# A change to a kernel

A Trainium2 kernel in raw Bass. Each change is traced through the code before it is run; then its result is given, and at the end why.

## The inputs

From the reference program:

~~~python
kernel_name = 'mk_decoder_postln_d2_seqx_r8_d8f667'
~~~

The reference program's inputs, by name, type and shape:

~~~text
x: float32 [4, 512, 128]
ctx_1024: float32 [4, 77, 128]
mask_1x1xSxS2_ff0: float32 [1, 1, 512, 77]
L0_attn_w_Q: float32 [128, 128]
L0_attn_w_K: float32 [128, 128]
L0_attn_w_V: float32 [128, 128]
L0_xattn_wq: float32 [128, 128]
L0_xattn_wk: float32 [128, 128]
L0_xattn_wv: float32 [128, 128]
L0_xattn_wo: float32 [128, 128]
L0_ffn_W_fc: float32 [512, 128]
L0_ffn_W_proj: float32 [128, 512]
L1_attn_time_decay: float32 [128]
L1_attn_time_first: float32 [128]
L1_attn_time_mix_key: float32 [1, 1, 128]
L1_attn_time_mix_value: float32 [1, 1, 128]
L1_attn_time_mix_receptance: float32 [1, 1, 128]
L1_attn_w_key: float32 [128, 128]
L1_attn_w_value: float32 [128, 128]
L1_attn_w_receptance: float32 [128, 128]
L1_attn_w_output: float32 [128, 128]
L1_attn_rms_key: float32 [128]
L1_attn_rms_value: float32 [128]
L1_attn_rms_receptance: float32 [128]
L1_attn_rms_output: float32 [128]
L1_xattn_Wq: float32 [128, 128]
L1_xattn_bq: float32 [128]
L1_xattn_Wk: float32 [128, 128]
L1_xattn_bk: float32 [128]
L1_xattn_Wv: float32 [128, 128]
L1_xattn_bv: float32 [128]
L1_xattn_Wo: float32 [128, 128]
L1_xattn_bo: float32 [128]
L1_ffn_in_proj_w: float32 [384, 128]
L1_ffn_in_proj_b: float32 [384]
L1_ffn_out_w: float32 [128, 128]
L1_ffn_out_b: float32 [128]
L1_ffn_ln1_g: float32 [128]
L1_ffn_ln1_b: float32 [128]
L1_ffn_router_w: float32 [8, 128]
L1_ffn_router_b: float32 [8]
L1_ffn_w1: float32 [8, 128, 128]
L1_ffn_b1: float32 [8, 128]
L1_ffn_w2: float32 [8, 128, 128]
L1_ffn_b2: float32 [8, 128]
L1_ffn_ln2_g: float32 [128]
L1_ffn_ln2_b: float32 [128]
~~~

## The kernel

This version passes the check below. Parts that the changes do not touch are left out, as marked.

~~~python
from contextlib import ExitStack
import numpy as np
import concourse.bass as bass
from concourse import mybir
ALU = mybir.AluOpType
ACT = mybir.ActivationFunctionType
F32 = mybir.dt.float32
BF16 = mybir.dt.bfloat16
AX_X = mybir.AxisListType.X
P = 128
NB = 4
SEQ = 512
TB = SEQ // P
NT = NB * TB
NH = 16
HD = P // NH
CTX = 77
NCTX = NB * CTX
SCALE = HD ** -0.5
FC = 4
NE = 8
EPS = 1e-5
MAGIC = 1.5 * 2.0 ** 23
PENALTY = -1e30
NEG_LANES = 32
Q_PART = (0, 0, 1, 1, 0, 2)
K_PART = (0, 1, 0, 1, 2, 0)
SLOTS = len(Q_PART)
STACK = SLOTS * HD
AUG = STACK + 3
HALF = NH // 2
MATS = ["q0", "k0", "v0", "xq", "xk", "xv", "xo", "fc0", "fc1", "fc2", "fc3", "pj0", "pj1", "pj2", "pj3",
        "rk", "rv", "rr", "ro", "cq", "cqs", "ck", "cks", "cv", "co", "iq", "ik", "iv", "io"]
MATS += [f"w1_{e}" for e in range(NE)] + [f"w2_{e}" for e in range(NE)] + ["ident"]
ROWS = ["cv_b", "co_b", "iq_b", "ik_b", "iv_b", "io_b", "ln1_g", "ln1_b", "ln2_g", "ln2_b",
        "rms_k", "rms_v", "rms_r", "rms_o", "router_b"]
COLS = ["decay", "first", "mix_k", "mix_v", "mix_r", "cq_b", "cqs_b", "ck_b", "cks_b"]
COLS += [f"b1_{e}" for e in range(NE)]
LAYERS = 6
def transformer(nc, d, LAYERS=LAYERS):
    ctx = ExitStack()
    with ctx:
        def sb(name, shape, dt=F32):
            return ctx.enter_context(nc.sbuf_tensor(name, shape, dt))
# ... lines 45 to 62 left out
        ln_in = sb("ln_in", [P, 2, TB, P])
# ... lines 64 to 83 left out
        ps = ctx.enter_context(nc.psum_tensor("ps", [P, 8, 512], F32))
# ... lines 85 to 99 left out
        S = {n: ctx.enter_context(nc.semaphore("s_" + n)) for n in names}
        def mat(n):
            return mats[:, MATS.index(n), :]
        def row(n, tiles):
            return rows[:, ROWS.index(n):ROWS.index(n) + 1, :].to_broadcast([P, tiles, P])
        def col(n):
            return cols[:, COLS.index(n):COLS.index(n) + 1]
        def per_token(ap, width=P):
            return ap.unsqueeze(2).to_broadcast([P, ap.shape[1], width])
        def tiles(bank):
            return ps[:, bank, :].rearrange("p (t c) -> p t c", t=TB)
        VW = NH * (HD + 1)
        v_heads = v_aug[:, 0:NT * VW].rearrange("p (g h e) -> p g h e", g=NT, h=NH)
        def v_lhs(rows_, g, h):
            at = g * VW + h * (HD + 1)
            return v_aug[0:rows_, at:at + NEG_LANES]
        def stack(t, b, rows_, h, lo, hi):
            at = 64 * (b % 2)
            return t[at:at + rows_, b // 2, h, lo:hi]
# ... lines 119 to 143 left out
        def two(at):
            return r0[:, at:at + 2 * SEQ].rearrange("p (u q) -> p u q", u=2)
# ... lines 146 to 159 left out
        h_t = r0[:, 0:2048].rearrange("p (g c) -> p g c", g=NT)
        h_f = r0[:, 2048:4096].rearrange("p (b q) -> p b q", b=NB)
        c_f = r0[:, 4096:5120].rearrange("p (b q) -> p b q", b=2)
        rank = arena[:, 8192:8960].rearrange("p (i t e f) -> p i t e f", i=3, t=TB, e=NE)
# ... lines 164 to 174 left out
                if k in (16, 40):
                    yield ("proj", 2 if k == 16 else 3)
                while made < min(n_a, 2 * k + 46):
                    yield ("a", made)
                    made += 1
                    if made % (HALF * TB) == 0:
                        yield ("max", made // (HALF * TB) - 1)
                g, hh = k // 4, k % 4
                yield ("b", k)
                if hh == 1 and g > 0:
                    yield ("pv", g - 1)
                if hh == 2 and g > 0 and g % 2 == 0:
                    yield ("copy", g // 2 - 1)
                if hh == 3 and g > 0 and g % 2 == 0:
                    yield ("norm", g // 2 - 1)
                    if (g // 2) % 4 == 0:
                        yield ("ln_a", g // 8 - 1)
                if hh == 3 and g % 8 == 1 and g > 8:
                    yield ("ln_b", g // 8 - 1)
            g = NB * NH * 2 // 4
            yield ("pv", g - 1)
            yield ("copy", g // 2 - 1)
            yield ("norm", g // 2 - 1)
            yield ("ln_a", NB - 1)
            yield ("ln_b", NB - 1)
        def cross_attention():
            yield ("k", 0, 0)
            for b in range(NB):
                yield ("q", b, 0)
            for k in range(NT + 14):
                for kind, lag in (("pt", 5), ("s", 0), ("p", 1), ("pv", 6), ("norm", 7)):
                    if 0 <= k - lag < NT:
                        yield (kind, (k - lag) // TB, (k - lag) % TB)
                for kind, lag in (("at", 8), ("wo", 9), ("ln_b", 12)):
                    if 0 <= k - lag < NT and (k - lag) % TB == TB - 1:
                        yield (kind, (k - lag) // TB, 0)
        def rotated_attention():
            yield ("k", 0)
            for b in range(NB):
                yield ("q", b)
            made = 0
            for i in range(NB * NH // 2 + 8):
                while made < min(NT, i // 2 + 6):
                    yield ("a", made)
                    made += 1
                    if made % TB == 0:
                        yield ("max", made // TB - 1)
                if i < NB * NH // 2:
                    yield ("b", i)
                for kind, lag in (("pv", 2), ("copy", 3), ("norm", 4)):
                    if i >= lag and (i - lag) % 2 == 0 and (i - lag) // 2 < NT:
                        yield (kind, (i - lag) // 2)
                for kind, lag in (("at", 11), ("wo", 12), ("ln_b", 17), ("qkv", 18)):
                    if i >= lag and (i - lag) % (NH // 2) == 0 and (i - lag) // (NH // 2) < NB:
                        yield (kind, (i - lag) // (NH // 2))
            yield ("ln_b", NB - 1)
            yield ("qkv", NB - 1)
        def recurrent():
            slots, n = [], 0
            for s in range(4 * NB + 4):
                b, w = (s // 4, s % 4) if s % 4 < 3 else (s // 4 - 1, 3)
                there = 0 <= b < NB
                slots.append((n, b, w) if there else None)
                n += there
            for s in range(len(slots) + 6):
                b = (s - 5) // 4
                chain = s % 4 in (1, 2) and 0 <= b < NB
                for kind, lag in (("mix", 0), ("wkv", 1), ("lin", 3), ("quant", 2), ("rms", 0), ("wkv", 2),
                                  ("scale", 1), ("sums", 0), ("turned", 3), ("ln_b", 5)):
                    if kind == "wkv":
                        if chain:
                            yield (f"wkv{2 * (s % 4 - 1) + lag}", 0, b, 0)
                    elif 0 <= s - lag < len(slots) and slots[s - lag]:
                        if kind != "ln_b" or slots[s - lag][2] == 3:
                            yield (kind, *slots[s - lag])
        def unit(u):
            return u // 2, (u % 2) * HALF
        def last_layer():
            for kind, g in (("score", 0), ("score", 1), ("weigh", 0), ("score", 2), ("weigh", 1), ("turn", 0),
                            ("score", 3), ("out", 0), ("weigh", 2), ("turn", 1), ("out", 1), ("h", 0),
                            ("weigh", 3), ("prob", 0), ("pick", 0), ("turn", 2), ("h", 1)):
                yield (kind, g, 0)
            between = {(0, 1): [("prob", 1)], (0, 2): [("out", 2)], (0, 3): [("pick", 1), ("turn", 3)],
                       (0, 4): [("h", 2)], (0, 5): [("prob", 2), ("out", 3)],
                       (0, 7): [("pick", 2)], (1, 1): [("h", 3)], (1, 2): [("prob", 3)], (1, 4): [("pick", 3)]}
            for g in range(1, TB + 1):
                for e, kind in ((2, "sum1"), (4, "norm1"), (5, "sum2"), (7, "norm2")):
                    between[g, e] = between.get((g, e), []) + [(kind, g - 1)]
            for g in range(TB + 1):
                for e in range(1, NE):
                    if g < TB or e == 1:
                        yield ("expert", g, e)
                    for what in between.get((g, e), []):
                        yield (*what, 0)
        def norm_of(kind, b):
            return {"out": 5 * NB + b, "sum1": 5 * NB + TB + 2 * b, "sum2": 5 * NB + TB + 2 * b + 1}[kind]
        def group(g):
            return x_t[:, :, :].rearrange("p (b t) c -> p b t c", b=NB)[:, :, g, :]
        def final(b):
            return (LAYERS - 1) * NB + b if LAYERS < 6 else norm_of("sum2", b)
        N_SMALL = 13
        @block.sync
        def _(sp):
            sp.dma_start(x_f[:, :, :], d["x_f"]).then_inc(S["load_x"], 16)
            sp.dma_start(mats[:, 0:3, :], d["mats"][:, 0:3, :]).then_inc(S["load_x"], 16)
            sp.dma_start(cols[:, :], d["cols"]).then_inc(S["load_s"], 16)
            sp.dma_start(mats[:, len(MATS) - 1, :], d["mats"][:, len(MATS) - 1, :]).then_inc(S["load_s"], 16)
            sp.dma_start(ctx_f[:, :], d["ctx_f"]).then_inc(S["load_s"], 16)
            sp.dma_start(x_t[:, :, :], d["x_t"]).then_inc(S["load_s"], 16)
            sp.dma_start(mask[:, :, :], d["mask"]).then_inc(S["load_s"], 16)
            sp.dma_start(rope_q[:, :, :], d["rope_q"]).then_inc(S["load_s"], 16)
            sp.dma_start(rope_k[:, :, :], d["rope_k"]).then_inc(S["load_s"], 16)
            sp.dma_start(router[:, :], d["router"]).then_inc(S["load_s"], 16)
            sp.dma_start(b2[:, :], d["b2"]).then_inc(S["load_s"], 16)
            sp.dma_start(tri[:, :], d["tri"]).then_inc(S["load_s"], 16)
            sp.dma_start(iota[:, :], d["iota"]).then_inc(S["load_s"], 16)
            sp.dma_start(pen[:, :, :], d["pen"]).then_inc(S["load_s"], 16)
            sp.dma_start(rows[:, :, :], d["rows"].partition_broadcast(P)).then_inc(S["load_s"], 16)
            sp.dma_start(mats[:, 3:len(MATS) - 1, :], d["mats"][:, 3:len(MATS) - 1, :]).then_inc(S["load_w"], 16)
            def stacks(t, b, src, part_of):
                for s in range(SLOTS):
                    at = 64 * (b % 2) + s * HD
                    sp.dma_start(t[at:at + HD, b // 2, :, :], src[:, part_of[s], :])\
                      .then_inc(S[f"stack_dma{b}"], 16)
            sp.wait_ge(S["setup_dve"], 1)
            for kind, i in self_attention():
                if kind == "proj":
                    sp.wait_ge(S["q_lo"], i + 1)
                    stacks(q_st, i, parts[:, 2 * (i % 2)], Q_PART)
                    sp.wait_ge(S["k_lo"], i + 1)
                    stacks(k_st, i, parts[:, 2 * (i % 2) + 1], K_PART)
                elif kind == "max":
                    b, h0 = unit(i)
                    sp.wait_ge(S["m_lo"], i + 1)
                    for j in range(3):
                        at = 64 * (b % 2) + STACK + j
                        sp.dma_start(q_st[at:at + 1, b // 2, h0:h0 + HALF, :], max_p[:, i % 2, j, :])\
                          .then_inc(S[f"m_dma{i}"], 16)
            def cross_stack(n, t, b, width, part_of, columns):
                for s in range(SLOTS):
                    at = 64 * (b % 2) + s * HD
                    sp.dma_start(t[at:at + HD, b // 2, :, :], parts[:, n % 4, part_of[s], columns:columns + width])\
                      .then_inc(S[f"x_dma{n}"], 16)
            def cross():
                for kind, b, t in cross_attention():
                    if kind == "k":
                        sp.wait_ge(S["x_lo"], 1)
                        sp.wait_ge(S["st"], NB * NH * 2)
                        for c in range(NB):
                            cross_stack(0, kc_st, c, CTX, K_PART, c * CTX)
                    elif kind == "q":
                        sp.wait_ge(S["x_lo"], b + 2)
                        cross_stack(1 + b, q_st, b, SEQ, Q_PART, 0)
            def rotated():
                for kind, i in rotated_attention():
                    if kind == "k":
                        sp.wait_ge(S["x_lo"], 6)
                        for c in range(NB):
                            cross_stack(5, kr_st, c, CTX, K_PART, c * CTX)
                    elif kind == "q":
                        sp.wait_ge(S["x_lo"], 7 + i)
                        cross_stack(6 + i, q_st, i, SEQ, Q_PART, 0)
                    elif kind == "max":
                        sp.wait_ge(S["m_lo"], 2 * NB + i + 1)
                        for j in range(3):
                            at = 64 * (i % 2) + STACK + j
                            sp.dma_start(q_st[at:at + 1, i // 2, :, :], cm_p[:, i % 2, j, :])\
                              .then_inc(S[f"m_dma{i}"], 16)
# ... lines 343 to 357 left out
        def _(pe):
            readers = [[] for _ in range(8)]
            def take(bank, *by):
                for s, n in readers[bank]:
                    pe.wait_ge(S[s], n)
                readers[bank] = list(by)
                return ps[:, bank, :]
            def mm(out, lhs, rhs, start=True, stop=True, **k):
                return nc.tensor.matmul(out, lhs, rhs, start=start, stop=stop, **k)
            ident = mat("ident")
            def turn(out, src, n=TB):
                for t in range(n):
                    last = nc.tensor.transpose(out[:, t * P:(t + 1) * P], src[:, t, :], ident)
                return last
            def ln_b(n):
                pe.wait_ge(S["ln_x"], TB * (n + 1))
                out = take(7, ("ln_f", n + 1))
                b = n % NB
                turn(out, x_t[:, TB * b:TB * b + TB, :]).then_inc(S["ln_t"], 1)
            pe.wait_ge(S["load_x"], 32)
            for kind, i in self_attention():
# ... lines 379 to 431 left out
                elif kind == "norm":
                    pe.wait_ge(S["ot"], i + 1)
                    turn(take(7, ("attn", i + 1)), o_f[:, i % 2, :].rearrange("p (t c) -> p t c", t=TB))\
                        .then_inc(S["ott"], 1)
                elif kind == "ln_b":
                    ln_b(i)
            def cross_v(x):
                out = take(4, ("x_v", x + 1))
                for c in range(NB):
                    last = mm(out[0:CTX, c * P:(c + 1) * P], ctx_f[:, c * CTX:(c + 1) * CTX], mat("xc"[x] + "v"))
                last.then_inc(S["x_vraw"], 1)
            def cross():
                for kind, b, t in cross_attention():
# ... lines 445 to 479 left out
                    elif kind == "norm":
                        pe.wait_ge(S["x_ot"], n + 1)
                        turn(take(6, ("x_attn", n + 1)), o_f[:, n % 2, :].rearrange("p (t c) -> p t c", t=TB))\
                            .then_inc(S["x_ott"], 1)
                    elif kind == "at":
                        pe.wait_ge(S["x_attn"], 4 * (b + 1))
                        turn(take(6, ("x_af", b + 1)), d_t[:, TB * b:TB * b + TB, :]).then_inc(S["x_at"], 1)
                    elif kind == "wo":
                        pe.wait_ge(S["x_af"], b + 1)
# ... lines 489 to 494 left out
            def rotated():
                for kind, i in rotated_attention():
# ... lines 497 to 543 left out
                    elif kind == "norm":
                        pe.wait_ge(S["x_ot"], NT + i + 1)
                        turn(take(7, ("x_attn", NT + i + 1)), o_f[:, i % 2, :].rearrange("p (t c) -> p t c", t=TB))\
                            .then_inc(S["x_ott"], 1)
                    elif kind == "at":
                        pe.wait_ge(S["x_attn"], NT + TB * (i + 1))
                        turn(take(7, ("x_af", NB + i + 1)), d_t[:, TB * i:TB * i + TB, :]).then_inc(S["x_at"], 1)
                    elif kind == "wo":
                        pe.wait_ge(S["x_af"], NB + i + 1)
# ... lines 553 to 558 left out
                    elif kind == "qkv" and LAYERS > 5:
                        pe.wait_ge(S["ln_f"], 4 * NB + i + 1)
                        i0 = MATS.index("iq")
                        for t in range(TB):
                            g = TB * i + t
                            mm(take(4 + g % 2, ("i_qkv", g + 1))[:, 0:3 * P], x_f[:, i, t * P:(t + 1) * P],
                               mats[:, i0:i0 + 3, :]).then_inc(S["i_raw"], 1)
            pe.wait_ge(S["load_w"], 16)
            if LAYERS > 1:
                cross()
            if LAYERS > 2:
                for b in range(NB + 1):
                    if b < NB:
                        pe.wait_ge(S["ln_f"], NB + b + 1)
                        for f in range(FC):
                            n = FC * b + f
                            mm(take(n % 3, ("f_r", n + 1)), mat(f"fc{f}"), x_f[:, b, :]).then_inc(S["f_h"], 1)
                    if b > 0:
                        c = b - 1
                        pe.wait_ge(S["f_sq"], FC * (c + 1))
                        out = take(3 + c % 2, ("f_y", c + 1))
                        for t in range(TB):
                            for f in range(FC):
                                last = mm(out[:, t * P:(t + 1) * P], fh[:, c % 2, f, t * P:(t + 1) * P],
                                          mat(f"pj{f}"), start=(f == 0), stop=(f == FC - 1))
                        last.then_inc(S["f_yraw"], 1)
                for b in range(NB):
                    ln_b(2 * NB + b)
            if LAYERS > 3:
                pe.wait_ge(S["r_abs"], 4)
                pe.wait_ge(S["setup"], 1)
                mm(take(6, ("r_wq", 4))[:, 0:4], ones[:, :], w_abs[:, :]).then_inc(S["r_sum"], 1)
                for kind, n, b, w in recurrent():
                    if kind == "mix":
                        if w < 3:
                            pe.wait_ge(S["r_mix"], 3 * b + w + 1)
                            out, src = take(n % 2, ("r_u", n + 1), ("r_sq", n + 1)), mixed[:, n % 2, :]
                        else:
                            pe.wait_ge(S["r_w"], b + 1)
                            out, src = take(n % 2, ("r_z", b + 1)), wkv
                        turn(out, src.rearrange("p (t c) -> p t c", t=TB)).then_inc(S["r_zt"], 1)
                    elif kind == "quant":
                        pe.wait_ge(S["r_xq"], n + 1)
                        out = take(2, ("r_xf", n + 1)).bitcast(BF16)
                        for t in range(TB):
                            last = nc.tensor.transpose(out[:, t * P:(t + 1) * P], x_q[:, n % 2, t * P:(t + 1) * P],
                                                       ident_b[:, :])
                        last.then_inc(S["r_xt"], 1)
                    elif kind == "lin":
                        pe.wait_ge(S["r_xf"], n + 1)
                        if n == 0:
                            pe.wait_ge(S["r_wq"], 4)
                        out = take(3, ("r_kt", n + 1))
                        for t in range(TB):
                            last = mm(out[:, t * P:(t + 1) * P], x_qf[:, n % 2, t * P:(t + 1) * P], w_q[:, w, :])
                        last.then_inc(S["r_mm"], 1)
                    elif kind == "turned" and w < 2:
                        pe.wait_ge(S["r_kt"], n + 1)
                        turn(take(4 + w, ("r_kf", 2 * b + w + 1)),
                             lin[:, n % 2, :].rearrange("p (t c) -> p t c", t=TB)).then_inc(S["r_ktt"], 1)
                    elif kind == "ln_b":
                        ln_b(3 * NB + b)
            if LAYERS > 4:
                rotated()
            if LAYERS > 5:
                for kind, b, e in last_layer():
                    if kind == "turn":
                        out = take(4, ("i_cf", b + 1))
                        for q in range(NB):
                            pe.wait_ge(S["i_pp"], NB * b + q + 1)
                            for k in range(NB):
                                last = mm(out[:, q * P:(q + 1) * P], pv_t[:, b % 2, q, k, :], ident,
                                          start=(k == 0), stop=(k == NB - 1))
                        last.then_inc(S["i_ct"], 1)
                    elif kind == "out":
                        pe.wait_ge(S["i_cf"], b + 1)
                        out = take(5, ("ln_mv", norm_of("out", b) + 1))
                        for t in range(TB):
                            last = mm(out[:, t * P:(t + 1) * P], c_f[:, b % 2, t * P:(t + 1) * P], mat("io"))
                        last.then_inc(S["i_out"], 1)
                    elif kind == "h":
                        pe.wait_ge(S["ln_g"], b + 1)
                        turn(take(6, ("g_hf", b + 1)), h_t[:, TB * b:TB * b + TB, :]).then_inc(S["g_ht"], 1)
                    elif kind == "prob":
                        pe.wait_ge(S["g_hf"], b + 1)
                        out = take(7, ("g_d", b + 1))
                        for t in range(TB):
                            last = mm(out[:, t * NE:(t + 1) * NE], h_f[:, b, t * P:(t + 1) * P], router[:, :])
                        last.then_inc(S["g_raw"], 1)
                    elif kind == "pick":
                        pe.wait_ge(S["g_oh"], b + 1)
                        out = take(7, ("g_ohf", 2 * b + 2))
                        for t in range(TB):
                            last = nc.tensor.transpose(out[0:NE, t * P:(t + 1) * P], gates[:, 8 + b % 2, t, :], ident)
                        last.then_inc(S["g_oht"], 1)
                    elif kind == "expert":
                        m = (NE - 1) * b + e - 1
                        if b < NB:
                            if e == 1:
                                pe.wait_ge(S["g_ohf"], 2 * b + 2)
                                acc = take(2 + b % 2, ("ln_mv", norm_of("sum1", b) + 1))
                                for t in range(TB):
                                    mm(acc[:, t * P:(t + 1) * P], oh_f[:, b, t * P:(t + 1) * P], b2[:, :],
                                       start=(t == 0), stop=False, skip_group_check=True)
                            h = take(m % 2, ("e_g", m + 1))
                            mm(h, mat(f"w1_{e}"), h_f[:, b, :], stop=False)
                            mm(h, pen[:, e, :], oh_b[:, b, :], start=False).then_inc(S["e_h"], 1)
                        if m > 0:
                            b_, e_ = divmod(m - 1, NE - 1)
                            pe.wait_ge(S["e_g"], m)
                            for t in range(TB):
                                last = mm(ps[:, 2 + b_ % 2, t * P:(t + 1) * P], hid[:, (m - 1) % 2, t * P:(t + 1) * P],
                                          mat(f"w2_{e_ + 1}"), start=False, stop=(e_ == NE - 2), skip_group_check=True)
                            last.then_inc(S["e_o"], 1)
        @block.scalar
        def _(act):
            def ln_scale(n, b, out):
                act.wait_ge(S["ln_rs"], n + 1)
                u = n % 2
                for t in range(TB):
                    nc.scalar.activation(out[:, t, :], ln_in[:, u, t, :], ACT.Identity,
                                         scale=ln_rs[:, u, t, 1:2], bias=ln_rs[:, u, t, 3:4])\
                        .then_inc(S["ln_x"], 1)
            def ln_apply(n):
                b = n % NB
                ln_scale(n, b, x_t[:, TB * b:TB * b + TB, :])
                act.wait_ge(S["ln_t"], n + 1)
                nc.scalar.copy(x_f[:, b, :], ps[:, 7, :]).then_inc(S["ln_f"], 1)
            for kind, i in self_attention():
                if kind == "proj":
                    bq, bk, bv = (0, 1, 2) if i == 0 else (3, 6, 7) if i == 1 else (7, 7, 7)
                    for w, bank, k in (("q", bq, 0), ("k", bk, 1)):
                        act.wait_ge(S[w + "_raw"], i + 1)
                        if i >= 2:
                            act.wait_ge(S[f"stack_dma{i - 2}"], 16 * 2 * SLOTS)
                        nc.scalar.copy(parts[:, 2 * (i % 2) + k, 0, :], ps[:, bank, :]).then_inc(S[w + "_hi"], 1)
                        act.wait_ge(S[w + "_res"], i + 1)
                        nc.scalar.copy(parts[:, 2 * (i % 2) + k, 1, :], rest[:, k, :]).then_inc(S[w + "_mid"], 1)
                    act.wait_ge(S["v_raw"], i + 1)
                    act.wait_ge(S["setup_dve"], 1)
                    nc.scalar.copy(v_heads[:, TB * i:TB * i + TB, :, 0:HD],
                                   ps[:, bv, :].rearrange("p (t h e) -> p t h e", t=TB, h=NH))\
                        .then_inc(S["v_sb"], 1)
                elif kind == "max":
                    act.wait_ge(S["m_t"], i + 1)
                    if i >= 2:
                        act.wait_ge(S[f"m_dma{i - 2}"], 48)
                    nc.scalar.copy(max_p[:, i % 2, 0, :], ps[0:HALF, 7, :]).then_inc(S["m_hi"], 1)
                    act.wait_ge(S["m_res"], i + 1)
                    nc.scalar.copy(max_p[:, i % 2, 1, :], max_r[:, :]).then_inc(S["m_mid"], 1)
                elif kind == "b":
                    g, hh = divmod(i, 4)
                    if hh == 0 and g >= 2:
                        act.wait_ge(S["pv"], g - 1)
                    act.wait_ge(S["st"], i + 1)
                    nc.scalar.activation(e_buf[:, g % 2, hh, :, :], ps[:, 2 * (i % 2):2 * (i % 2) + 2, :], ACT.Exp,
                                         scale=SCALE).then_inc(S["exp"], 1)
                elif kind == "copy":
                    act.wait_ge(S["pv"], 2 * (i + 1))
                    if i >= 2:
                        act.wait_ge(S["ott"], i - 1)
                    nc.scalar.copy(o_f[:, i % 2, :], ps[:, 6, :]).then_inc(S["ot"], 1)
                elif kind == "ln_b":
                    ln_apply(i)
            def high_and_middle(n, src, width):
                if n >= 4:
                    act.wait_ge(S[f"x_dma{n - 4}"], 16 * SLOTS * (NB if n % 5 == 4 else 1))
                nc.scalar.copy(parts[:, n % 4, 0, 0:width], src).then_inc(S["x_hi"], 1)
                act.wait_ge(S["x_res"], n + 1)
                nc.scalar.copy(parts[:, n % 4, 1, 0:width], rest[:, n % 2, 0:width]).then_inc(S["x_mid"], 1)
# ... lines 729 to 801 left out
                    if b < NB:
                        for f in range(FC):
                            n = FC * b + f
                            act.wait_ge(S["f_h"], n + 1)
                            if n >= 2:
                                act.wait_ge(S["f_sq"], n - 1)
                            nc.scalar.activation(fr[:, n % 2, :], ps[:, n % 3, :], ACT.Relu).then_inc(S["f_r"], 1)
                    if b > 0:
                        act.wait_ge(S["f_yraw"], b)
                        if b > 2:
                            act.wait_ge(S["ln_mv"], 2 * NB + b - 2)
                        nc.scalar.copy(fy[:, (b - 1) % 2, :], ps[:, 3 + (b - 1) % 2, :]).then_inc(S["f_y"], 1)
                for b in range(NB):
                    ln_apply(2 * NB + b)
            if LAYERS > 3:
                for w in range(4):
                    nc.scalar.activation(wkv[:, w * P:(w + 1) * P], mat("r" + "kvro"[w]), ACT.Abs, accum_out=w_abs[:, w:w + 1])\
                        .then_inc(S["r_abs"], 1)
                nc.scalar.activation(log_w[:, 0:1], col("decay"), ACT.Exp).then_inc(S["r_eps"], 1)
                for kind, n, b, w in recurrent():
                    u = n % 2
                    if kind == "rms":
                        if n >= 2:
                            act.wait_ge(S["r_ss"], n - 1)
                        if w < 3:
                            act.wait_ge(S["r_u"], n + 1)
                            src = ps[:, u, :]
                        else:
                            act.wait_ge(S["r_z"], b + 1)
                            src = gated.rearrange("p t c -> p (t c)")
                        nc.scalar.activation(squares[:, u, :], src, ACT.Square).then_inc(S["r_sq"], 1)
                    elif kind == "scale":
                        act.wait_ge(S["r_r2"], n + 1)
                        if n >= 2:
                            act.wait_ge(S["r_xq"], n - 1)
                        for t in range(TB):
                            nc.scalar.activation(shifted_q[:, u, t * P:(t + 1) * P], weighed[:, u, t * P:(t + 1) * P],
                                                 ACT.Identity, scale=tok[:, u, 5, t:t + 1], bias=consts[:, 2:3])\
                                .then_inc(S["r_q"], 1)
                    elif kind == "quant":
                        act.wait_ge(S["r_xt"], n + 1)
                        if n >= 2:
                            act.wait_ge(S["r_mm"], n - 1)
                        nc.scalar.copy(x_qf[:, u, :], ps[:, 2, :].bitcast(BF16)[:, 0:SEQ]).then_inc(S["r_xf"], 1)
                    elif kind == "turned" and w < 2:
                        act.wait_ge(S["r_ktt"], 2 * b + w + 1)
                        if b >= 2:
                            act.wait_ge(S["r_w"], b - 1)
                        nc.scalar.copy((key_f, val_f)[w][:, b % 2, :], ps[:, 4 + w, :]).then_inc(S["r_kf"], 1)
                    elif kind == "turned" and w == 2:
                        act.wait_ge(S["r_kt"], n + 1)
                        if b:
                            act.wait_ge(S["r_z"], b)
                        nc.scalar.activation(gate, lin[:, u, :], ACT.Tanh, scale=0.5).then_inc(S["r_tanh"], 1)
                    elif kind == "ln_b":
                        ln_apply(3 * NB + b)
                    elif kind == "wkv2":
                        act.wait_ge(S["r_arg1"], b + 1)
                        if b:
                            act.wait_ge(S["r_w"], b)
                        nc.scalar.activation(ex[:, 0:2, :], arg[:, 0:2, :], ACT.Exp).then_inc(S["r_exp1"], 1)
                    elif kind == "wkv3":
                        act.wait_ge(S["r_arg2"], b + 1)
                        nc.scalar.activation(ex[:, 2:4, :], arg[:, 2:4, :], ACT.Exp).then_inc(S["r_exp2"], 1)
            if LAYERS > 4:
                rotated()
            if LAYERS > 5:
                for kind, b, e in last_layer():
                    if kind == "score":
                        act.wait_ge(S["i_sc"], b + 1)
                        if b >= 2:
                            act.wait_ge(S["i_pp"], NB * (b - 1))
                        nc.scalar.activation(pr[:, b % 2], sc[:, b % 2], ACT.Exp, scale=SCALE).then_inc(S["i_exp"], 1)
                    elif kind == "turn":
                        act.wait_ge(S["i_ct"], b + 1)
                        if b >= 2:
                            act.wait_ge(S["i_out"], b - 1)
                        nc.scalar.copy(c_f[:, b % 2, :], ps[:, 4, :]).then_inc(S["i_cf"], 1)
                    elif kind == "h":
                        ln_scale(norm_of("out", b), b, ln_in[:, norm_of("out", b) % 2, :, :])
                        act.wait_ge(S["g_ht"], b + 1)
                        nc.scalar.copy(h_f[:, b, :], ps[:, 6, :]).then_inc(S["g_hf"], 1)
                    elif kind == "prob":
                        act.wait_ge(S["g_d"], b + 1)
                        nc.scalar.activation(gates[:, 2, :, :], gates[:, 1, :, :], ACT.Exp).then_inc(S["g_exp"], 1)
                    elif kind == "pick":
                        act.wait_ge(S["g_oht"], b + 1)
                        nc.scalar.copy(oh_f[:, b, :], ps[0:NE, 7, :]).then_inc(S["g_ohf"], 1)
                        nc.scalar.copy(oh_b[:, b, :], ps[0:NE, 7, :]).then_inc(S["g_ohf"], 1)
                    elif kind == "expert" and b < NB:
                        m = (NE - 1) * b + e - 1
                        act.wait_ge(S["e_h"], m + 1)
                        if m >= 2:
                            act.wait_ge(S["e_o"], m - 1)
                        nc.scalar.activation(hid[:, m % 2, :], ps[:, m % 2, :], ACT.Gelu, bias=col(f"b1_{e}"))\
                            .then_inc(S["e_g"], 1)
                    elif kind == "norm1":
                        n = norm_of("sum1", b)
                        ln_scale(n, b, ln_in[:, n % 2, :, :])
                    elif kind == "norm2":
                        ln_scale(norm_of("sum2", b), b, group(b))
        @block.vector
        def _(dve):
            steps = [0]
            def after(ins):
                steps[0] += 1
                ins.then_inc(S["dve"], 1)
                dve.wait_ge(S["dve"], steps[0])
            def ln_stats(n, add):
                u = n % 2
                if n >= 2:
                    dve.wait_ge(S["ln_x"], TB * (n - 1))
                add(ln_in[:, u, :, :])
                for t in range(TB):
                    last = nc.vector.bn_stats(ln_st[:, u, t, :], ln_in[:, u, t, :])
                after(last)
                for t in range(TB):
                    last = nc.vector.bn_aggr(ln_mv[:, u, t, :], ln_st[:, u, t, :])
                last.then_inc(S["ln_mv"], 1)
            nc.vector.memset(ones[:, :], 1.0)
            nc.vector.memset(v_aug[:, :], 1.0)
            nc.vector.memset(q_st[:, :, :, :].rearrange("p a h q -> p (a h q)").bitcast(F32), 0.0)
            after(nc.vector.memset(k_st[:, :, :, :], 1.0))
            nc.vector.memset(consts[:, 0:1], EPS)
            nc.vector.memset(consts[:, 1:2], -0.5)
            after(nc.vector.memset(consts[:, 2:3], MAGIC))
            nc.vector.memset(consts[:, 3:4], -1.0).then_inc(S["setup_dve"], 1)
            for kind, i in self_attention():
                if kind == "proj":
                    bq, bk, bv = (0, 1, 2) if i == 0 else (3, 6, 7) if i == 1 else (7, 7, 7)
                    for w, bank, k in (("q", bq, 0), ("k", bk, 1)):
                        dve.wait_ge(S[w + "_hi"], i + 1)
                        pt = parts[:, 2 * (i % 2) + k]
                        nc.vector.tensor_tensor(rest[:, k, :], ps[:, bank, :], pt[:, 0, :], ALU.subtract)\
                            .then_inc(S[w + "_res"], 1)
                        dve.wait_ge(S[w + "_mid"], i + 1)
                        nc.vector.tensor_tensor(pt[:, 2, :], rest[:, k, :], pt[:, 1, :], ALU.subtract)\
                            .then_inc(S[w + "_lo"], 1)
                elif kind == "a":
                    u, r = divmod(i, HALF * TB)
                    if r == 0 and u >= 2:
                        dve.wait_ge(S["m_t"], u - 1)
                    dve.wait_ge(S["a_s"], i + 1)
                    nc.vector.tensor_reduce(max_t[:, u % 2, r % TB, r // TB:r // TB + 1], ps[:, 4 + i % 2, :], AX_X,
                                            ALU.max, negate=True).then_inc(S["a_max"], 1)
                elif kind == "max":
                    dve.wait_ge(S["m_hi"], i + 1)
                    mp = max_p[:, i % 2]
                    nc.vector.tensor_tensor(max_r[:, :], ps[0:HALF, 7, :], mp[:, 0, :], ALU.subtract)\
                        .then_inc(S["m_res"], 1)
                    dve.wait_ge(S["m_mid"], i + 1)
                    nc.vector.tensor_tensor(mp[:, 2, :], max_r[:, :], mp[:, 1, :], ALU.subtract)\
                        .then_inc(S["m_lo"], 1)
                elif kind == "norm":
                    b, q = divmod(i, 4)
                    dve.wait_ge(S["ott"], i + 1)
                    o = ps[:, 7, :].rearrange("p (t j e) -> p t j e", t=TB, j=4)
                    after(nc.vector.reciprocal(recip[:, i % 2, :, :], o[:, :, :, HD]))
                    nc.vector.tensor_tensor(
                        d_t[:, TB * b:TB * b + TB, 32 * q:32 * q + 32].rearrange("p t (j e) -> p t j e", j=4),
                        o[:, :, :, 0:HD], recip[:, i % 2, :, :].unsqueeze(3).to_broadcast([P, TB, 4, HD]),
                        ALU.mult).then_inc(S["attn"], 1)
                elif kind == "ln_a":
                    b = i
                    dve.wait_ge(S["attn"], 4 * (b + 1))
                    ln_stats(i, lambda y: after(nc.vector.tensor_tensor(
                        y, d_t[:, TB * b:TB * b + TB, :], x_t[:, TB * b:TB * b + TB, :], ALU.add)))
            def residues(n, src, width):
                pt = parts[:, n % 4]
                dve.wait_ge(S["x_hi"], n + 1)
                nc.vector.tensor_tensor(rest[:, n % 2, 0:width], src, pt[:, 0, 0:width], ALU.subtract)\
                    .then_inc(S["x_res"], 1)
                dve.wait_ge(S["x_mid"], n + 1)
                nc.vector.tensor_tensor(pt[:, 2, 0:width], rest[:, n % 2, 0:width], pt[:, 1, 0:width], ALU.subtract)\
                    .then_inc(S["x_lo"], 1)
            def divide(bank, n, b, quad):
                o = ps[:, bank, :].rearrange("p (t j e) -> p t j e", t=TB, j=4)
                after(nc.vector.reciprocal(recip[:, n % 2, :, :], o[:, :, :, HD]))
                return nc.vector.tensor_tensor(
                    d_t[:, TB * b:TB * b + TB, 32 * quad:32 * quad + 32].rearrange("p t (j e) -> p t j e", j=4),
                    o[:, :, :, 0:HD], recip[:, n % 2, :, :].unsqueeze(3).to_broadcast([P, TB, 4, HD]), ALU.mult)
# ... lines 983 to 1016 left out
            def qkv_bias(b, t):
                g, i0 = TB * b + t, ROWS.index("iq_b")
                dve.wait_ge(S["i_raw"], g + 1)
                nc.vector.tensor_tensor(qkv[:, b, t, :], ps[:, 4 + g % 2, 0:3 * P],
                                        rows[:, i0:i0 + 3, :].rearrange("p i c -> p (i c)"), ALU.add)\
                    .then_inc(S["i_qkv"], 1)
# ... lines 1023 to 1075 left out
                        def add(y, b=i):
                            after(nc.vector.tensor_tensor(y, tiles(7), row("co_b", TB), ALU.add))
                            after(nc.vector.tensor_tensor(y, y, x_t[:, TB * b:TB * b + TB, :], ALU.add))
# ... lines 1079 to 1084 left out
            if LAYERS > 2:
                TH, SP_ = 1.0, [0.9, 0.2]
# ... lines 1087 to 1219 left out
            if LAYERS > 5:
# ... lines 1221 to 1224 left out
                for kind, b, e in last_layer():
# ... lines 1226 to 1228 left out
                    if kind == "score":
# ... lines 1230 to 1239 left out
                        tt(sc[:, u], sc[:, u], most.unsqueeze(2).to_broadcast(all_pairs), ALU.subtract)\
                            .then_inc(S["i_sc"], 1)
                    elif kind == "weigh":
                        u = b % 2
                        total, inv = sc_n[:, 3 * u + 1], sc_n[:, 3 * u + 2]
# ... lines 1245 to 1251 left out
                        def add(y):
                            after(tt(y, tiles(5), row("io_b", TB), ALU.add))
                            after(tt(y, y, xb, ALU.add))
                        ln_stats(norm_of("out", b), add)
                    elif kind == "h":
# ... lines 1257 to 1259 left out
                        tt(hb, hb, row("ln1_b", TB), ALU.add).then_inc(S["ln_g"], 1)
                    elif kind == "prob":
                        dve.wait_ge(S["g_raw"], b + 1)
                        after(tt(g[0], ps[:, 7, 0:TB * NE].rearrange("p (t e) -> p t e", t=TB),
# ... lines 1264 to 1266 left out
                        tt(g[1], g[0], wide(one[0]), ALU.subtract).then_inc(S["g_d"], 1)
                    elif kind == "pick":
                        dve.wait_ge(S["g_exp"], b + 1)
                        after(nc.vector.tensor_reduce(one[1], g[2], AX_X, ALU.add))
# ... lines 1271 to 1286 left out
                        tt(g[8 + b % 2], numbers, wide(one[3]), ALU.is_equal).then_inc(S["g_oh"], 1)
                    elif kind == "sum1":
                        dve.wait_ge(S["e_o"], (NE - 1) * (b + 1))
                        ln_stats(norm_of("sum1", b), lambda y: after(tt(y, tiles(2 + b % 2), hb, ALU.add)))
                    elif kind == "sum2":
                        n = norm_of("sum1", b)
                        dve.wait_ge(S["ln_x"], TB * (n + 1))
                        m = ln_in[:, n % 2, :, :]
# ... lines 1295 to 1298 left out
        def _(pool):
            steps = [0]
            def after(ins):
                steps[0] += 1
                ins.then_inc(S["pool"], 1)
                pool.wait_ge(S["pool"], steps[0])
            pool.wait_ge(S["load_s"], 16 * N_SMALL)
            nc.gpsimd.tensor_copy(ident_b[:, :], mat("ident")).then_inc(S["setup"], 1)
            def ln_scales(n):
                u = n % 2
                pool.wait_ge(S["ln_mv"], n + 1)
                mean, var = ln_mv[:, u, :, 0], ln_mv[:, u, :, 1]
                r = ln_rs[:, u, :, :]
                after(nc.gpsimd.tensor_tensor(r[:, :, 0], var, consts[:, 0:1].to_broadcast([P, TB]), ALU.add))
                after(nc.gpsimd.tensor_tensor(r[:, :, 1], r[:, :, 0], consts[:, 1:2].to_broadcast([P, TB]), ALU.pow))
                after(nc.gpsimd.tensor_tensor(r[:, :, 2], mean, r[:, :, 1], ALU.mult))
                nc.gpsimd.tensor_tensor(r[:, :, 3], r[:, :, 2], consts[:, 3:4].to_broadcast([P, TB]), ALU.mult)\
                    .then_inc(S["ln_rs"], 1)
# ... lines 1317 to 1320 left out
            def cross():
                for kind, b, t in cross_attention():
                    if kind == "s":
                        n = TB * b + t
                        z = zs[:, b % 2, t, :, :]
                        pool.wait_ge(S["x_mx"], n + 1)
                        nc.gpsimd.tensor_tensor(z, z, x_mx[:, n % 2, :].unsqueeze(2).to_broadcast([P, NH, CTX]),
                                                ALU.subtract).then_inc(S["x_sub"], 1)
                    elif kind == "wo":
                        ln_scales(NB + b)
            def rotated():
                for kind, i in rotated_attention():
                    if kind == "wo":
                        ln_scales(4 * NB + i)
# ... lines 1335 to 1353 left out
            if LAYERS > 5:
                for kind, b, e in last_layer():
                    if kind == "weigh":
                        pool.wait_ge(S["i_p"], b + 1)
                        if b >= 2:
                            pool.wait_ge(S["i_ct"], b - 1)
                        for q in range(NB):
                            tt(pv_t[:, b % 2, q].rearrange("p s (h e) -> p s h e", h=NH),
                               pr[:, b % 2, q].unsqueeze(3).to_broadcast([P, NB, NH, HD]),
                               qkv[:, :, b, 2 * P:3 * P].rearrange("p s (h e) -> p s h e", h=NH), ALU.mult)\
                                .then_inc(S["i_pp"], 1)
                    elif kind in ("out", "sum1", "sum2"):
                        ln_scales(norm_of(kind, b))
def head_last(w):
    return w.reshape(*w.shape[:-1], NH, HD).swapaxes(-1, -2).reshape(w.shape)
def swapped(w):
    return np.roll(w, P // 2, axis=-1)
def rope_tables():
    out = []
    inv = (1.0 / 10000.0 ** (np.arange(0, HD, 2, dtype=np.float32) / HD)).astype(np.float32)
    for n in (SEQ, CTX):
        t = np.arange(n, dtype=np.float32)
        f = np.outer((10.0 * (t / n)).astype(np.float32), inv).astype(np.float32).T
        cos, sin = np.cos(f), np.sin(f)
        tab = np.stack([np.concatenate([cos, cos]), np.concatenate([-sin, sin])], 1)
        out.append(np.repeat(tab, NH, axis=0).astype(np.float32))
    return out
def lay_out(i):
# ... lines 1382 to 1398 left out
    rows = {"cv_b": f["L1_xattn_bv"], "co_b": f["L1_xattn_bo"], "iq_b": inb[0:P], "ik_b": inb[P:2 * P],
# ... lines 1400 to 1402 left out
            "router_b": np.tile(f["L1_ffn_router_b"], P // NE)}
# ... lines 1404 to 1413 left out
    out = {
# ... lines 1415 to 1420 left out
        "tri": np.tile(np.tril(np.ones((NE, NE), np.float32), -1).reshape(1, -1), (P, 1)),
        "iota": np.tile(np.arange(NE, dtype=np.float32), (P, 1)),
# ... lines 1423 to 1425 left out
def kernel(**inputs):
    import concourse.bacc as bacc
    from concourse.bass_utils import run_bass_kernel_spmd
    arrays = lay_out(inputs)
    nc = bacc.Bacc("TRN2", target_bir_lowering=False, num_devices=1)
    d = {n: nc.dram_tensor("in_" + n, a.shape, mybir.dt.from_np(a.dtype), kind="ExternalInput").ap()
         for n, a in arrays.items()}
    d["out"] = nc.dram_tensor("out_x", (NB, SEQ, P), F32, kind="ExternalOutput").ap()
    transformer(nc, d)
    r = run_bass_kernel_spmd(nc, [{"in_" + n: a for n, a in arrays.items()}], core_ids=[0])
    return r.results[0]["out_x"]
~~~

## The check

Each version is built for the chip and then run in the instruction-level simulator with its race detector on. The run must end, and the outputs must be finite and agree with the reference within bounds. A version can fail by a data race, a semaphore race, a deadlock, NaN or inf, wrong values, a read of memory that it has not written, or a refusal by the build. The simulator fills memory that was never written with NaN and refuses most reads of bytes that still belong to an earlier tile.

## Change 1, to the kernel above

~~~diff
--- before.py
+++ after.py
@@ -252,14 +252,20 @@
         def last_layer():
             for kind, g in (("score", 0), ("score", 1), ("weigh", 0), ("score", 2), ("weigh", 1), ("turn", 0),
                             ("score", 3), ("out", 0), ("weigh", 2), ("turn", 1), ("out", 1), ("h", 0),
-                            ("weigh", 3), ("prob", 0), ("pick", 0), ("turn", 2), ("h", 1)):
+                            ("h_f", 0), ("weigh", 3), ("prob", 0), ("pick", 0), ("hot", 0)):
                 yield (kind, g, 0)
-            between = {(0, 1): [("prob", 1)], (0, 2): [("out", 2)], (0, 3): [("pick", 1), ("turn", 3)],
-                       (0, 4): [("h", 2)], (0, 5): [("prob", 2), ("out", 3)],
-                       (0, 7): [("pick", 2)], (1, 1): [("h", 3)], (1, 2): [("prob", 3)], (1, 4): [("pick", 3)]}
-            for g in range(1, TB + 1):
+            between = {(0, 1): [("turn", 2), ("h", 1)], (0, 2): [("out", 2)], (0, 3): [("h_f", 1)],
+                       (0, 4): [("prob", 1), ("pick", 1)], (0, 5): [("h", 2)], (0, 6): [("turn", 3)],
+                       (0, 7): [("hot", 1), ("h_f", 2)],
+                       (1, 1): [("prob", 2), ("pick", 2)], (1, 2): [("out", 3)], (1, 3): [("sum1", 0)],
+                       (1, 4): [("hot", 2)], (1, 5): [("h", 3), ("norm1", 0)], (1, 6): [("sum2", 0)],
+                       (1, 7): [("h_f", 3)],
+                       (2, 1): [("prob", 3), ("pick", 3)], (2, 2): [("norm2", 0)], (2, 3): [("sum1", 1)],
+                       (2, 4): [("hot", 3)]}
+            for g in range(2, TB + 1):
                 for e, kind in ((2, "sum1"), (4, "norm1"), (5, "sum2"), (7, "norm2")):
-                    between[g, e] = between.get((g, e), []) + [(kind, g - 1)]
+                    if (g, e) != (2, 2):
+                        between[g, e] = between.get((g, e), []) + [(kind, g - 1)]
             for g in range(TB + 1):
                 for e in range(1, NE):
                     if g < TB or e == 1:
@@ -636,7 +642,7 @@
                         for t in range(TB):
                             last = mm(out[:, t * P:(t + 1) * P], c_f[:, b % 2, t * P:(t + 1) * P], mat("io"))
                         last.then_inc(S["i_out"], 1)
-                    elif kind == "h":
+                    elif kind == "h_f":
                         pe.wait_ge(S["ln_g"], b + 1)
                         turn(take(6, ("g_hf", b + 1)), h_t[:, TB * b:TB * b + TB, :]).then_inc(S["g_ht"], 1)
                     elif kind == "prob":
@@ -645,7 +651,7 @@
                         for t in range(TB):
                             last = mm(out[:, t * NE:(t + 1) * NE], h_f[:, b, t * P:(t + 1) * P], router[:, :])
                         last.then_inc(S["g_raw"], 1)
-                    elif kind == "pick":
+                    elif kind == "hot":
                         pe.wait_ge(S["g_oh"], b + 1)
                         out = take(7, ("g_ohf", 2 * b + 2))
                         for t in range(TB):
@@ -879,12 +885,13 @@
                         nc.scalar.copy(c_f[:, b % 2, :], ps[:, 4, :]).then_inc(S["i_cf"], 1)
                     elif kind == "h":
                         ln_scale(norm_of("out", b), b, ln_in[:, norm_of("out", b) % 2, :, :])
+                    elif kind == "h_f":
                         act.wait_ge(S["g_ht"], b + 1)
                         nc.scalar.copy(h_f[:, b, :], ps[:, 6, :]).then_inc(S["g_hf"], 1)
                     elif kind == "prob":
                         act.wait_ge(S["g_d"], b + 1)
                         nc.scalar.activation(gates[:, 2, :, :], gates[:, 1, :, :], ACT.Exp).then_inc(S["g_exp"], 1)
-                    elif kind == "pick":
+                    elif kind == "hot":
                         act.wait_ge(S["g_oht"], b + 1)
                         nc.scalar.copy(oh_f[:, b, :], ps[0:NE, 7, :]).then_inc(S["g_ohf"], 1)
                         nc.scalar.copy(oh_b[:, b, :], ps[0:NE, 7, :]).then_inc(S["g_ohf"], 1)
~~~

### Trace

1. The diff, hunk by hunk.
 - `last_layer()`: the prologue loses `("turn", 2)` and `("h", 1)` and gains `("h_f", 0)` and `("hot", 0)`. `between` is rewritten. The generated part starts at g=2 and skips (2,2). PE, ACT, DVE and Pool walk this list.
 - PE: the branch `"h"` becomes `"h_f"` (bank 6, waits `ln_g`, increments `g_ht`). The branch `"pick"` becomes `"hot"` (bank 7, waits `g_oh`, increments `g_oht`).
 - ACT: `"h"` keeps `ln_scale`; `"h_f"` takes the bank 6 copy (`g_ht`, `g_hf`). `"pick"` becomes `"hot"` (bank 7, `g_ohf`).

2. Is every item yielded exactly once? turn: 0, 1 in the prologue, 2 at (0,1), 3 at (0,6). out: 0, 1, then (0,2), (1,2). h: 0, then (0,1), (0,5), (1,5). h_f: 0, then (0,3), (0,7), (1,7). prob and pick: 0, then (0,4), (1,1), (2,1). hot: 0, then (0,7), (1,4), (2,4). Tile 0's sums: sum1 (1,3), norm1 (1,5), sum2 (1,6), norm2 (2,2). Tile 1: sum1 (2,3), given by hand because (2,2) is skipped; then norm1 (2,4), sum2 (2,5), norm2 (2,7). Tiles 2 and 3 follow at g=3 and g=4. Each occurs once, ascending.

3. Does the norm count stay monotone? `norm_of` gives out = 20..23, then sum1 0 = 24, sum2 0 = 25, sum1 1 = 26. DVE meets out2, out3 (1,2), sum1 0 (1,3), sum2 0 (1,6), sum1 1 (2,3): 22, 23, 24, 25, 26. ACT scales h0, h1, h2, h3 (20..23), then norm1 0 (24, same place (1,5), listed after h3), norm2 0 (25), norm1 1 (26). Pool's `out`, `sum1`, `sum2` ascend too. So `ln_mv`, `ln_rs` and `ln_x` mean what their waits assume.

4. Can `ln_in` be overwritten early, now that h lies farther from out? `ln_stats(n, add)` waits `ln_x >= TB * (n - 1)`. For out2 (22, slot 0) that is 84, norm 20 scaled, and DVE's h0 is earlier on its own queue. out3 (23, slot 1) needs 88, h1 at (0,1). sum1 0 (24, slot 0) needs 92, h2 at (0,5), whose DVE part also comes before. sum2 0 (25, slot 1) needs 96, h3 at (1,5), and DVE's h3 precedes it. sum1 1 (26, slot 0) follows sum2 0, which reads slot 0. For DVE's own earlier reads the queue order counts together with DVE's wait in `after`. The DVE reads inside h at 1257 to 1259 are left out, but the final `tt(hb, hb, ...)` uses their result, so the read of the scaled tile comes earlier and is likely waited for with `after`. Slot reuse is ordered.

5. Does the split of h lose an edge? PE `h_f` waits `ln_g >= b + 1`, incremented by DVE's last h instruction. ACT `h_f` waits `g_ht >= b + 1`. The next `take(6, ...)` waits `g_hf`. `h_f[:, b, :]` is read by prob b after `pe.wait_ge(S["g_hf"], b + 1)`, and experts of tile b start after prob b on PE: prob1 at (0,4) before (1,1), prob2 at (1,1) before (2,1), prob3 at (2,1) before (3,1). Each wait remains with its consumer.

6. Bank 7 alternates prob0, hot0, prob1, hot1, prob2, hot2, prob3, hot3. `take(7)` makes hot b wait `g_d >= b + 1`, and prob b+1 wait `g_ohf >= 2b + 2`. At (0,7) hot1 waits `g_d` 2; at (1,1) prob2 waits `g_ohf` 4, both ACT copies of hot1. No two engines meet in bank 7. `oh_f` and `oh_b` are consumed at expert (b,1), which waits `g_ohf` 2b+2; hot1, hot2, hot3 at (0,7), (1,4), (2,4) precede (1,1), (2,1), (3,1).

7. Could pick b+2 on DVE overwrite `gates[:, 8 + b % 2]` before hot b has read it, since pick and hot are now apart? DVE prob2 waits on `g_raw`, whose third increment comes from PE prob2 matmuls, after hot0's transposes; the Trainium skill's TensorE page has matmuls finish in program order. pick3 against hot1 closes likewise through prob3. `gates[2]`: ACT prob b+1 waits `g_d`, incremented by DVE after pick b.

8. Deadlock at the tightest places.
 - DVE sum1 0 at (1,3) waits `e_o >= 7`. PE expert (1,1) has m=7 and posts the increment for m=6. It needs `e_g` 7 (ACT expert (0,7)) and `g_ohf` 4 (ACT hot1 at (0,7)). hot1 needs `g_oh` 2, DVE pick1 at (0,4). PE h_f2 at (0,7) needs `ln_g` 3, DVE h2 at (0,5), which needs ACT h2 at (0,5), `ln_rs` 23, Pool out2, DVE out2 (0,2). All lie before (1,3) on DVE.
 - ACT h3 at (1,5) needs `ln_rs` 24, DVE out3 (1,2), PE out3, `i_cf` 4, ACT turn3 at (0,6). Earlier.
 - ACT norm1 0 at (1,5) needs `ln_rs` 25, sum1 0 at (1,3). ACT norm2 0 at (2,2) needs DVE sum2 0 at (1,6), which needs `ln_x` 100 from norm1 0.
 - PE expert (2,1) takes bank 2 and waits `ln_mv` 25, sum1 0. Satisfied without anything later.
 - DVE sum1 1 at (2,3) waits `e_o` 14, PE expert (2,1), m=14, with `g_ohf` 6 from hot2 at (1,4).
 No cycle appears.

9. turn2 now follows expert (0,1) and turn3 follows expert (0,6). Pool weigh3 waits `i_ct >= 2`, turn1 in the prologue. PE turn2 waits `i_pp` 12, turn3 16; ACT turn2 waits `i_out` 1, turn3 `i_out` 2. Bank 4 has only `i_cf` readers here and bank 5 waits `ln_mv`. Experts use banks 0 to 3, so accumulation in bank 2 or 3 meets no foreign `first_mm`.

10. One new overlap: ACT now writes `hid` for m=0 while turn2 may still read `pv_t` slot 0. The declarations of `hid` and `pv_t` are left out, so an alias in the arena cannot be excluded from printed lines. In the earlier order turn3 already stood after expert (0,3), so `hid` and `pv_t` slot 1 were live together; only slot 0 is new.

11. `norm2` 0 writes `group(0)` of `x_t` after DVE's sum2 0 via `ln_rs` 26; out0 and sum2 0 of that group precede it, and each tile's group is separate. The output waits at 343 to 357 are left out; the order of `ln_x` they can count on is unchanged.

12. Weighing: counts, slots, banks and queue orders all close. The riskiest new access is pick b+2 writing `gates[:, 8 + b % 2]` with hot b detached; the `g_raw` wait behind PE order closes it. The residue is the unseen layout of `hid`. The forecast is a pass.

Verdict before the run: it passes the check (chance of passing: 88 in 100).

### Result

The version passed the check.

## Why change 1 passed

A near version failed with a data race:

~~~text
RaceCondition: Single-core race (core 0)
READ(ln_in) without proper synchronization with prior op WRITE(ln_in) which is Activation instruction #635, but this READ is only synchronized with Activation instructions through #634.
Prior Instruction I-5901 : ACT Activation wait:S[s_ln_rs]>=24 out=[dt.float32@ln_in_set+512:[[1024, 128], [1, 128]]] in=[dt.float32@ln_in_set+512:[[1024, 128], [1, 128]], dt.float32@ln_rs_set+19:[[32, 128], [1, 1]], dt.float32@ln_rs_set+17:[[32, 128], [1, 1]], 0] func=ActivationFunctionType.Identity  update:S[s_ln_x]++1
[cut]
~~~

From that version to this one:

~~~diff
--- before.py
+++ after.py
@@ -259,5 +259,5 @@
                        (0, 7): [("hot", 1), ("h_f", 2)],
                        (1, 1): [("prob", 2), ("pick", 2)], (1, 2): [("out", 3)], (1, 3): [("sum1", 0)],
-                       (1, 4): [("hot", 2)], (1, 5): [("norm1", 0), ("h", 3)], (1, 6): [("sum2", 0)],
+                       (1, 4): [("hot", 2)], (1, 5): [("h", 3), ("norm1", 0)], (1, 6): [("sum2", 0)],
                        (1, 7): [("h_f", 3)],
                        (2, 1): [("prob", 3), ("pick", 3)], (2, 2): [("norm2", 0)], (2, 3): [("sum1", 1)],
~~~

The delicate place is `(1, 5): [("h", 3), ("norm1", 0)]`. Both items run `ln_scale` on ACT. Each of their four activations increments the one counter `S["ln_x"]`, which carries no norm number. A reader waiting on a count therefore gets the right tile only if ACT scales the norms in ascending order. `norm_of("out", 3)` is 23 and `norm_of("sum1", 0)` is 24, so `h` 3 must bring the count to 96 and `norm1` 0 to 100.

The near version lists `norm1` 0 first. Its four increments take `ln_x` from 92 to 96 before norm 23 is scaled. The message's write fits `h` 3, t = 0: `wait:S[s_ln_rs]>=24` is norm 23, and `ln_in_set+512` is slot 1. It is Activation #635, and the read is synchronized only through #634, which is likely `norm1` 0's last. The printed part of the message does not name the reader. It is likely DVE's `h` 3, whose own wait is left out; the printed form in `sum2` is `dve.wait_ge(S["ln_x"], TB * (n + 1))`, which gives 96 for norm 23.

The rule, that a counting wait guards data only if its count cannot be reached before the access it guards is complete, comes from the code, and the message shows it broken. The original schedule also kept the order: `h` 3 at (1, 1), `norm1` 0 at (1, 4).

The trace in hindsight. The forecast was right. Step 3 decided it: it listed ACT's norms as 20 to 23, then 24 "listed after h3", and concluded that the `ln_x` waits keep their meaning. The near version breaks just that order. Step 4's counts 84, 88, 92 and 96 recount correctly. Step 12 ranked `gates[:, 8 + b % 2]` as riskiest; that access closes through `g_raw`, while the near version shows the tighter place was the pair at (1, 5). Step 4's account of DVE inside `h`, step 10 on `hid` and `pv_t`, and step 11 on the output waits rest on left-out lines. The pass settles those doubts for the simulator; the chip was not run.

To carry over. When a schedule list is reordered and several items increment one shared counter, list the increments in the producing engine's order and check that each wait's count is still reached by the item it guards.
